# A change to a kernel

A Trainium2 kernel in raw Bass. Each change is traced through the code before it is run; then its result is given, and at the end why.

## The inputs

The reference program's inputs, by name, type and shape:

~~~text
L0_attn_x: float32 [2, 1024, 128]
L0_attn_W_q: float32 [128, 128]
L0_attn_W_k: float32 [128, 128]
L0_attn_W_v: float32 [128, 128]
L0_attn_W_o: float32 [128, 128]
L0_ffn_ln_gamma: float32 [128]
L0_ffn_ln_beta: float32 [128]
L0_ffn_fc1_q: int32 [128, 512]
L0_ffn_fc1_scales: float32 [1, 512]
L0_ffn_fc1_bias: float32 [512]
L0_ffn_fc2_q: int32 [512, 128]
L0_ffn_fc2_scales: float32 [4, 128]
L0_ffn_fc2_bias: float32 [128]
L1_attn_ln_gamma: float32 [128]
L1_attn_ln_beta: float32 [128]
L1_attn_Wq: float32 [128, 128]
L1_attn_bq: float32 [128]
L1_attn_Wk: float32 [128, 128]
L1_attn_bk: float32 [128]
L1_attn_Wv: float32 [128, 128]
L1_attn_bv: float32 [128]
L1_attn_Wo: float32 [128, 128]
L1_attn_bo: float32 [128]
L1_attn_mu: float32 [1, 1, 1, 1]
L1_ffn_w_gate: int32 [384, 128]
L1_ffn_w_up: int32 [384, 128]
L1_ffn_w_down: int32 [128, 384]
L2_attn_norm1_g: float32 [128]
L2_attn_norm1_b: float32 [128]
L2_attn_qkv_w: float32 [384, 128]
L2_attn_proj_w: float32 [128, 128]
L2_attn_proj_b: float32 [128]
L2_attn_norm2_g: float32 [128]
L2_attn_norm2_b: float32 [128]
L2_attn_fc1_w: float32 [512, 128]
L2_attn_fc1_b: float32 [512]
L2_attn_fc2_w: float32 [128, 512]
L2_attn_fc2_b: float32 [128]
L2_ffn_gate_w: float32 [16, 128]
L2_ffn_gate_bias: float32 [16]
L2_ffn_gate_proj: float32 [16, 176, 128]
L2_ffn_up_proj: float32 [16, 176, 128]
L2_ffn_down_proj: float32 [16, 128, 176]
L2_ffn_shared_gate_w: float32 [352, 128]
L2_ffn_shared_up_w: float32 [352, 128]
L2_ffn_shared_down_w: float32 [128, 352]
L3_attn_Wq: float32 [128, 128]
L3_attn_bq: float32 [128]
L3_attn_Wk: float32 [128, 128]
L3_attn_bk: float32 [128]
L3_attn_Wv: float32 [128, 128]
L3_attn_bv: float32 [128]
L3_attn_Wo: float32 [128, 128]
L3_attn_bo: float32 [128]
L3_ffn_Wr: float32 [128, 8]
L3_ffn_br: float32 [8]
L3_ffn_W1: float32 [8, 128, 512]
L3_ffn_b1: float32 [8, 512]
L3_ffn_W2: float32 [8, 512, 128]
L3_ffn_b2: float32 [8, 128]
~~~

## The kernel

This version passes the check below. Parts that the changes do not touch are left out, as marked.

~~~python
import concourse.bass as bass
from concourse import mybir
from contextlib import ExitStack
F32 = mybir.dt.float32
BF16 = mybir.dt.bfloat16
F32R = mybir.dt.float32r
I32 = mybir.dt.int32
ALU = mybir.AluOpType
ACT = mybir.ActivationFunctionType
AX = mybir.AxisListType
P = 128
D = 128
B = 2
S = 1024
TOK = B * S
NT = TOK // P
CH = 512
NC = TOK // CH
# ... lines 19 to 51 left out
def sandwich(nc, x, w, cols, rows, rope, fc1q, fc2q, s2row, l1int, l2fc, r2w, r2b, moe2,
             r3b, moe3a, moe3b, consts, out):
    ctx = ExitStack()
    with ctx:
# ... lines 56 to 85 left out
        identb = sb("identb", [P, P], BF16)
        masks = sb("masks", [P, 2 * 2 * P + P // 2], BF16)
# ... lines 88 to 96 left out
        PS = ctx.enter_context(nc.psum_tensor("PS", [P, 8 * CH], F32))
        def bank(i, a=0, b=CH):
            return PS[:, i * CH + a:i * CH + b]
# ... lines 100 to 168 left out
        class Edge:
# ... lines 170 to 178 left out
            def count(self, c, counted):
                return sum(counted(edges[n]) for n, k in ORDER[:ORDER.index((self.name, c)) + 1])
            def n_y(self, c):
                return self.count(c, lambda e: e.norm_y)
            def n_x(self, c):
                return self.count(c, lambda e: e.turn)
            def n_keep(self, c):
                return self.count(c, lambda e: e.keep)
# ... lines 187 to 244 left out
        def dve_edge(dve, own, e, before=lambda c: None):
# ... lines 246 to 326 left out
        A = {}
# ... lines 328 to 330 left out
        COMMON = "proj qf rope part0 res part1 part2 vt vall q_wr ld0 ld1 vg o_sb aT aTs "
# ... lines 332 to 370 left out
        def act_values(act, L, c):
# ... lines 372 to 374 left out
            act.activation(dst[:, c // QH, :, k0:k0 + TPC, :],
                           bank(4 + c).rearrange("p (k g e) -> p g k e", k=TPC, g=HG), ACT.Copy)\
               .then_inc(A[L, "vall"], 1)
# ... lines 378 to 525 left out
        MAXES = [(0, 0), (6, 1), (2, 0), (7, 1), (6, 0), (5, 0), (5, 1), (4, 1), (4, 0), (7, 0), (3, 0), (1, 0)]
        NMAX = 2 * len(MAXES)
        LEAD = 10
        RING0 = (4, 5, 7)
        MASKQ = [masks[:, P * i:P * i + P] for i in range(2)]
        MASKK = [masks[:, 2 * P + P * i:2 * P + P * i + P] for i in range(2)]
        EYE64 = masks[:, 4 * P:4 * P + P // 2]
# ... lines 533 to 549 left out
        def pe_max(pe, slots, m):
            g, u = divmod(m, NMAX)
# ... lines 552 to 573 left out
        def dve_max(dve, slots, m):
            g, u = divmod(m, NMAX)
# ... lines 576 to 584 left out
            if u == NMAX - 1:
# ... lines 586 to 597 left out
        def pe_max_turn(pe, slots, g):
# ... lines 599 to 601 left out
            pe.transpose(PS[:, slot(k, 0):slot(k, 0) + CH].bitcast(BF16)[0:NROW, 0:P],
                         NB[g % 2][:, :, :].rearrange("p t n -> p (t n)"), identb[:, :]).then_inc(A[0, "a_mm"], 1)
# ... lines 604 to 651 left out
            cut = q0 + (CH - q0) // 2 if kt and CH - q0 > 2 * P else CH
            a, b = ((q0, cut), (cut, CH))[part]
            if part == 0:
                pe.wait_ge(A[0, "b_exp"], HG * (t + 1))
                if kt == 0:
                    if g or qh:
                        pe.wait_ge(A[0, "o_sb"], QH * g + qh)
                    pe.wait_ge(A[0, "vg"], g + 1)
            if a == b:
                return
            last = s + 1 in HALF
            for h in range(HG):
                ins = pe.matmul(PS[32 * h:32 * h + VC, 6 * CH + a:6 * CH + b], Vg[g % 2][:, kt, h, :],
                                PB[t % 3][:, h, a:b], start=kt == 0, stop=last and b == CH)
            if b == CH:
                ins.then_inc(A[0, "pv"], 1)
        def act_out0(act, n):
            g, qh = divmod(n, QH)
            act.wait_ge(A[0, "pv"], NSTEP * g + HALF[qh])
            if n:
                act.wait_ge(A[0, "rope"], 2 * NC + n)
            act.activation(OS[:, :], bank(6), ACT.Copy).then_inc(A[0, "o_sb"], 1)
        def pe_out0(pe, slots, n):
            k = slots.take()
            pe_slot_free(pe, k)
            pe.wait_ge(A[0, "o_sb"], n + 1)
            for i in range(TPC):
                ins = pe.transpose(PS[:, slot(k, 0) + i * P:slot(k, 0) + i * P + P], OS[:, i * P:i * P + P],
                                   ident[:, :])
            ins.then_inc(A[0, "a_mm"], 1)
        def dve_out0(dve, slots, n):
            k = slots.take()
            dve.wait_ge(A[0, "a_mm"], k + 1)
            dve.wait_ge(A[0, "a_red"], k)
            v = PS[:, slot(k, 0):slot(k, 0) + CH].rearrange("p (i h e) -> p i h e", i=TPC, h=HG)
            dve.reciprocal(R4[:, :, :], v[:, :, :, HD]).then_inc(A[0, "rope"], 1)
            dve.wait_ge(A[0, "rope"], 2 * NC + n + 1)
            dve.tensor_tensor(group_place(n // QH, n % QH), v[:, :, :, 0:HD],
                              R4[:, :, :].unsqueeze(3).broadcast_to([P, TPC, HG, HD]), ALU.mult)\
               .then_inc(A[0, "a_red"], 1)
        def turn_due(m):
            g, u = divmod(m, NMAX)
            return g - 1 if u == 1 and 1 <= g <= NG else None
        def out_due(g, s):
            if s == 6:
                return QH * g
            return QH * g - 1 if s == 2 and g else None
        def pe_beside_attend0(pe, slots, g, s):
            if (g, s) == (6, 9):
                pe.wait_ge(A[0, "a_red"], slots.n)
                pe_turn_out(pe, 0, 0, 1)
            if (g, s) == (6, 10):
                pe_turn_out(pe, 0, 1, 3)
            if (g, s) == (7, 0):
                pe_out_y(pe, 0, 0, "o0", None, 1)
            if (g, s) == (7, 1):
                pe_out_y(pe, 0, 1, "o0", None, 3)
            if (g, s) == (7, 8):
                pe_turn_x(pe, edges[1], 0)
            if (g, s) == (7, 9):
                pe_turn_x(pe, edges[1], 1)
        def dve_beside_attend0(dve, own, g, s):
            e = edges[1]
            if g == 6 and s in (10, 11):
                c = s - 10
                dve.wait_ge(A[0, "aT"], c + 1)
                dve.tensor_copy(chunk(hT, c), bank(2 * c + 1)).then_inc(A[0, "aTs"], 1)
            if (g, s) == (7, 0):
                dve.wait_ge(c_in, 48)
                dve_mu_rows(dve, own)
            if g == 7 and s in (1, 2):
                dve_y(dve, own, e, s - 1)
            if g == 7 and s in (3, 5):
                dve_x(dve, own, e, s // 5)
            if (g, s) == (7, 7):
                dve_dequant0(dve)
            if g == 7 and s in (9, 10):
                c = s - 9
                dve.wait_ge(xt_ready, e.n_x(c))
                dve.tensor_scalar(chunk(hT, c), bank(e.t_at[c]), e.scale, e.bias, ALU.mult, ALU.add).then_inc(h_ready, 1)
# ... lines 732 to 737 stand in the diff
                pe_max(pe, slots, m)
                if turn_due(m) is not None:
# ... lines 740 to 745 stand in the diff
                    m = NMAX * (g + 1) + LEAD + 2 * s
                    if s == 0:
                        pe.wait_ge(A[0, "vall"], NC)
                        pe.wait_ge(A[0, f"m_ld{g % 3}"], 32 * (g // 3 + 1))
                    pe_scores(pe, g, s, 0)
                    unit(m)
                    if t:
                        pe_weighted(pe, t - 1, 0)
                    pe_scores(pe, g, s, 1)
                    unit(m + 1)
                    if t:
                        pe_weighted(pe, t - 1, 1)
                    if out_due(g, s) is not None:
                        pe_out0(pe, slots, out_due(g, s))
                    pe_beside_attend0(pe, slots, g, s)
            pe_weighted(pe, NSTEP * NG - 1, 0)
            pe_weighted(pe, NSTEP * NG - 1, 1)
            pe_out0(pe, slots, QH * NG - 1)
        def dve_attend0(dve, own):
            slots = Slots()
            def unit(m):
                dve_max(dve, slots, m)
                if turn_due(m) is not None:
                    dve_max_rows(dve, slots, turn_due(m))
            for m in range(NMAX + LEAD):
                unit(m)
            for g in range(NG):
                for s in range(NSTEP):
                    m = NMAX * (g + 1) + LEAD + 2 * s
                    unit(m)
                    unit(m + 1)
                    if out_due(g, s) is not None:
                        dve_out0(dve, slots, out_due(g, s))
                    dve_beside_attend0(dve, own, g, s)
            dve_out0(dve, slots, QH * NG - 1)
        def act_attend0(act):
            for g in range(NG):
                for s in range(NSTEP):
                    act_weights(act, g, s)
                    if s == 0 and g:
                        act_out0(act, QH * g - 1)
                    if s == TPC:
                        act_out0(act, QH * g)
            act_out0(act, QH * NG - 1)
        def sp_load0(sp, g):
            if g >= 3:
                sp.wait_ge(A[0, "b_mm"], HG * NSTEP * (g - 2))
            sp_load_group(sp, 0, Q0[g % 3], K0[g % 3], g, g % 3)
        def sp_attend0(sp):
            sp_stack_first(sp, 0, [(c, part) for c in range(QH) for part in range(3)])
            sp.wait_ge(A[0, "ones"], 1)
            sp_load0(sp, 0)
            sp.wait_ge(A[0, "ld0"], LD)
            for g in range(1, 3):
                sp_load0(sp, g)
            sp_stack_second(sp, 0)
            sp_max_rows(sp, 0)
            for g in range(NG):
                if g + 1 < NG:
                    sp_max_rows(sp, g + 1)
                if g + 3 < NG:
                    sp_load0(sp, g + 3)
        def pool_attend0(pool):
            for g in range(NG):
                if g:
                    pool.wait_ge(A[0, "pv"], NSTEP * (g - 1))
                pool_group_values(pool, 0, g, g % 2)
        GRP = 3
        NTILE = -(-HG * KT // GRP)
        RING = 5
        WEIGHT_AT = (5, 7, 9, 11, 13, 15, 17, 19)
        WEIGHT_LATE = (6, 7, 9, 11, 13, 15, 17, 19)
        OUT_AT = 21
        EX = arena(0, HG * KT * CH)
        GR = [arena(HG * KT * CH + GRP * CH * i, GRP * CH) for i in range(RING)]
        def tile_range(j):
            return GRP * j, min(HG * KT, GRP * j + GRP)
        def ex_tile(j):
            a, b = tile_range(j)
            return EX[:, a * CH:b * CH]
# ... lines 826 to 864 left out
        def pe_keep_clock(pe, g, count):
            for a in range(count):
                pe.matmul(bank(6), identb[:, :], QS[g % 2][:, a % 2, 0:CH], start=True, stop=True)
# ... lines 868 to 1254 left out
        def pe_first_between(pe):
# ... lines 1256 to 1259 left out
            pe.wait_ge(A[0, "a_red"], NG * (NMAX + 1 + QH))
# ... lines 1261 to 2548 left out
        def _(sp):
# ... lines 2550 to 2557 left out
            sp.dma_start(masks[:, :], consts.bitcast(BF16)).then_inc(c_in, 16)
# ... lines 2559 to 2572 left out
        def _(pool):
            pool.memset(ident[:, :], 0.0).then_inc(p_own, 1)
            pool.memset(identb[:, :], 0.0).then_inc(p_own, 1)
# ... lines 2576 to 2579 left out
            for m in (ident, identb):
# ... lines 2581 to 2593 left out
            pool.wait_ge(A[0, "vall"], NC)
# ... lines 2595 to 2599 left out
            pool.wait_ge(A[1, "vall"], NC)
# ... lines 2601 to 2607 left out
        def _(pe):
# ... lines 2609 to 2613 left out
            pe.wait_ge(A[1, "vall"], NC)
# ... lines 2615 to 2737 left out
~~~

## The check

Each version is built for the chip and then run in the instruction-level simulator with its race detector on. The run must end, and the outputs must be finite and agree with the reference within bounds. A version can fail by a data race, a semaphore race, a deadlock, NaN or inf, wrong values, a read of memory that it has not written, or a refusal by the build. The simulator fills memory that was never written with NaN and refuses most reads of bytes that still belong to an earlier tile.

## Change 1, to the kernel above

~~~diff
--- before.py
+++ after.py
@@ -732,6 +732,9 @@
             if (g, s) == (7, 11):
                 dve_keep(dve, own, e, 0)
                 dve_keep(dve, own, e, 1)
+        def pe_keep_clock0(pe, count):
+            for a in range(count):
+                pe.matmul(bank(6), identb[:, :], masks[:, 0:CH], start=True, stop=True)
         def pe_attend0(pe):
             slots = Slots()
             def unit(m):
@@ -740,6 +743,8 @@
                     pe_max_turn(pe, slots, turn_due(m))
             for m in range(NMAX + LEAD):
                 unit(m)
+                if m >= NMAX // 2:
+                    pe_keep_clock0(pe, 2)
             for g in range(NG):
                 for s in range(NSTEP):
                     t = NSTEP * g + s
~~~

### Trace

1. Hunk one adds `pe_keep_clock0`. It issues `count` matmuls into `bank(6)` (PSUM columns 3072:3584, 128 partitions), with stationary `identb[:, :]` and moving `masks[:, 0:CH]`. Hunk two calls it with count 2 in the prologue of `pe_attend0`, after `unit(m)`, when `m >= NMAX // 2`. No semaphore is touched.

2. Trips. `MAXES` has 12 entries, so `NMAX` is 24 and the prologue runs m = 0..33. Nothing is added for m = 0..11. Trips 12, 13, ..., 33 add two each, 44 matmuls in all. The g loop gets none.

3. Legality. `identb` is [128, 128] BF16. `masks` has 2*2*128 + 64 = 576 columns, so 0:512 is inside it. Contraction is 128, and the output is 128 partitions by 512 fp32 = 2048 bytes, exactly one bank. Both operands are bf16 in SBUF. The later `pe_keep_clock` has the same form with `QS`.

4. Are the operands written? `masks` is filled whole by `sp.dma_start(masks[:, :], consts.bitcast(BF16)).then_inc(c_in, 16)`. `MASKQ` and `MASKK` are its four 128-column pieces, exactly columns 0:512; the body of `pe_max` and what orders PE after `c_in` are left out. `identb` is zeroed by pool under `p_own`; the loop `for m in (ident, identb):` then completes it at left-out lines. Its printed PE use in this phase is `pe_max_turn`, first at m = 25 (g = 1, u = 1), 13 trips after the first new read. Any earlier PE wait that covers this is at left-out lines, so this operand stays unproved, though attention follows a whole projection phase.

5. Does a maximum slot live in bank 6? The pairs in `MAXES` look like banks at first, since (6, 1) occurs. They cover 0..7 with half 0 and 4..7 with half 1, which is the set of causal tile pairs, not banks. `RING0 = (4, 5, 7)` omits 6; the body of `slot` is left out. DVE's reads of slots, as in `dve_out0`, likely stay off bank 6, and the new writes then conflict with none of them.

6. Can an older reader of bank 6 still be running? `act_values` reads `bank(4 + c)`; NC is 2048/512 = 4, so c = 2 reads bank 6 and then increments `A[0, "vall"]`. The printed `pe.wait_ge(A[0, "vall"], NC)` stands in the g loop, after the new matmuls, so it does not guard them. Is there an earlier guard?

7. If the slots go by `RING0`, they reuse banks 4, 5 and 7, which the value copies also read, at c = 0, 1 and 3. If the ring is walked as named, the first three units already rewrite bank 7, and that needs the fourth value copy finished, hence `vall` at 4. A count of 4 includes the copy out of bank 6. By m = 12 every ring bank has been rewritten several times. The body of `slot` and `pe_slot_free` is left out, so this is an inference from `RING0`, not a printed wait.

8. Can a later reader meet the new writes? ACT's `act_out0` reads bank 6 after `act.wait_ge(A[0, "pv"], NSTEP * g + HALF[qh])`. `pv` is raised only by `pe_weighted` matmuls, issued after the prologue. The Trainium skill (PSUM page) has MATMULs complete in program order, so all 44 writes have landed by then.

9. Do the new values leak into sums? `pe_weighted` at kt = 0 has `start=kt == 0`. `cut` is CH there because its condition begins `if kt and`, so each h covers columns 0:512 in its own 32-partition quadrant at 32*h. The start flag clears that quadrant's bits and overwrites, so the mask product is gone from rows 0..VC-1. Rows from VC to 31 of a quadrant may keep it. `act_out0` copies them too, and the transpose turns them into columns past `HD`, while `dve_out0` reads only `0:HD` and `HD`. Identity times finite masks is finite, so nothing spreads provided the constants are finite; their values are not printed.

10. Deadlock and counts. The added matmuls neither wait nor increment, so `a_mm`, `a_red`, `pv` and the wait for `NG * (NMAX + 1 + QH)` keep their values. PE only takes longer in the prologue, and nothing can wait for ever on account of that.

11. Weighing. The riskiest new access is the first write of bank 6 at m = 12 against ACT's value copy. `RING0` containing bank 7, the last one copied, makes an earlier full wait on `vall` likely, though no printed line shows it. Second is `identb` read before m = 25. Later use is closed by `start=kt == 0` and the `pv` wait. The forecast is a pass, with a data race on bank 6 as the main alternative.

Verdict before the run: it passes the check (chance of passing: 70 in 100).

### Result

The version failed with a data race.

~~~text
PsumBankConflict: PSUM bank conflict (core 0): PE WRITE(PS) and the earlier Activation READ(PS) both use PSUM bank 6, partitions 0-31, and nothing orders them: the earlier instruction is Activation instruction #39 and engine PE is only synchronized with Activation instructions through #28.
Prior Instruction I-10823 : ACT Activation wait:S[L0_vt]>=3 out=[dt.float32@XH_set+1024:[[2048, 128], [256, 4], [1, 128]]] in=[dt.float32@PS_set+3072:[[4096, 128], [32, 4], [128, 4], [1, 32]], 0, 1, 0] func=ActivationFunctionType.Copy  update:S[L0_vall]++1
Current Instruction I-1694 :  PE Matmult out=[dt.float32@PS_set+3072:[[4096, 128], [1, 512]]] in=[dt.bfloat16@masks_set:[[576, 128], [1, 512]], dt.bfloat16@identb_set:[[128, 128], [1, 128]]] start_tensor_calc=True stop_tensor_calc=True tile_size=(128, 128) tile_position=(0, 0) 
~~~

## Trying a fix

Step 7 inferred an earlier `vall` guard from `RING0`; the message refutes it. The current instruction is PE's Matmult of `identb` and `masks` into PSUM column 3072, `bank(6)`. The earlier one is Activation #39, the `act_values` copy for c = 2: it reads 3072 and increments `L0_vall`. PE is synchronized with Activation only through #28. The printed `pe.wait_ge(A[0, "vall"], NC)` comes after the whole prologue, while `pe_keep_clock0(pe, 2)` starts writing at m = 12. PE therefore needs that completed copy before its first added write. NC = 4 counts all four copies, whatever their order. Waiting once at m = `NMAX // 2` supplies this, leaves units 0 to 11 and unit 12 unheld, and keeps all 44 matmuls. No other printed line of the change writes PSUM.

~~~diff
--- before.py
+++ after.py
@@ -744,4 +744,6 @@
             for m in range(NMAX + LEAD):
                 unit(m)
+                if m == NMAX // 2:
+                    pe.wait_ge(A[0, "vall"], NC)
                 if m >= NMAX // 2:
                     pe_keep_clock0(pe, 2)
~~~

The wait precedes the first added write, so the read of bank 6 by Activation #39 is ordered before all 44. No count changes. A deadlock would need a value copy to depend on a later maximum unit; the copy shown waits for `L0_vt`, which PE likely raises before attention, so this is unlikely. What remains is `identb`, whose ordering is not printed, and a possible other reader of bank 6. A pass is expected. Chance of passing: 87 in 100.

The patched version passed the check.

The run confirms that this wait orders the added writes after the value copy; the patched version was not run on a chip. The patch cures the fault and keeps all 44 matmuls. It orders somewhat more than the fault needs: units 13 to 33 now also stand behind all NC value copies, not just the one out of bank 6. That `L0_vt` is raised before attention was a guess at left-out lines, and the pass agrees with it.

## Why change 1 failed

The deciding rule is in the message and in the Trainium skill's PSUM page: a TensorE write and a ScalarE read of one bank and quadrant must be ordered. The page measured a hardware error and wrong read data when they overlap. Before the change, the printed bank 6 writes of this phase were those of `pe_weighted`, which is called only in and after the g loop, behind its wait on `vall`. A matmul that lands before the copy would also destroy the values it reads. On a chip the copy could therefore return wrong values; this version was not run on a chip.

The trace in hindsight. Step 7 went wrong. Step 6 had found the pair and the late wait, but step 7 reasoned "the first three units already rewrite bank 7, and that needs the fourth value copy finished". That took the entries of `RING0 = (4, 5, 7)` for PSUM banks rewritten before m = 12, and turned the supposed need for a wait into a wait.

The printed code pointed the other way. The only PE wait on layer 0's `vall` shown for this phase follows `for m in range(NMAX + LEAD)`, so the added matmuls moved bank 6 writes ahead of the one protection in view.

Step 5 rests on the same unproved reading of `RING0`, but its conclusion that no new write meets a DVE slot read agrees with the pass of the patched version, whose added wait names only ACT's copies. Step 4's doubt about `identb` did not show as a fault: the message does not report it, and the patched version makes the same reads, though behind the added wait. Steps 8 to 10 agree with its pass. Step 11 named the right risk, yet ranked it below a pass on step 7's inference.

To carry over. When filler matmuls are added before a phase's main loop, find the last read or write of their PSUM bank by each other engine, and the exact wait that orders it before the new write. If that wait stands below the new write, do not let the presumed reuse of other banks replace it.
